# A change to a kernel

A Trainium2 kernel in Tile. Each change is traced through the code before it is run; then its result is given, and at the end why.

## The inputs

From the reference program:

~~~python
kernel_name = 'mk_recurrent_d2_jaxref_r8_4f5700'
~~~

The reference program's inputs, by name, type and shape:

~~~text
L0_attn_x: float32 [16, 256, 128]
L0_attn_Wq: float32 [128, 512]
L0_attn_Wk: float32 [128, 512]
L0_attn_Wv: float32 [128, 128]
L0_attn_Wg: float32 [128, 128]
L0_attn_Wgk1: float32 [128, 16]
L0_attn_Wgk2: float32 [16, 512]
L0_attn_bgk2: float32 [512]
L0_attn_Wo: float32 [128, 128]
L0_attn_gnw: float32 [32]
L0_ffn_Wg: float32 [8, 128]
L0_ffn_W1: float32 [8, 512, 128]
L0_ffn_b1: float32 [8, 512]
L0_ffn_Wo: float32 [128, 256]
L0_ffn_bo: float32 [128]
L1_attn_w_qkv: float32 [128, 384]
L1_attn_w_proj: float32 [128, 128]
L1_ffn_router_w: float32 [16, 128]
L1_ffn_router_bias: float32 [16]
L1_ffn_bank_mag: float32 [16, 128, 256]
L1_ffn_bank_freq: float32 [16, 128, 256]
L1_ffn_bank_phase: float32 [16, 256]
L1_ffn_bank_down: float32 [16, 256, 128]
L1_ffn_norm_w: float32 [128]
~~~

## The kernel

This version passes the check below. Parts that the changes do not touch are left out, as marked.

~~~python
import itertools
import math
from contextlib import ExitStack
import concourse.bass as bass
# ... lines 5 to 11 stand in the diff
AF = mybir.ActivationFunctionType
ALU = mybir.AluOpType
AX = mybir.AxisListType
PSUM = bass.MemoryType.PSUM
P = 128
D = 128
SEQ = 256
CH = 64
BT = 512
NTL = BT // P
NSQ = BT // SEQ
GH, DK, DV = 4, 128, 32
LOW = 16
E0, H0 = 8, 256
AH, AD = 16, 8
E1, H1 = 16, 256
CPB = 8
CP0 = 4
NCH1 = E1 * H1 // P
NT32 = 4096 // P
SLT0 = (2 * 4096 + E0 * (P - 1)) // P
# ... lines 33 to 40 stand in the diff
NEG = -3.0e38
INV2PI = 1.0 / (2.0 * math.pi)
TWOPI = 6.283185
MAGIC = 12582912.0
LN_EXP = "natural_log_exp_and_others"
TRIG = "silu_and_others"
def bc(ap, shape):
    return ap.to_broadcast(shape)
def ib(ap, n):
    s = list(ap.shape)
    return ap.unsqueeze(len(s)).to_broadcast(s + [n])
# ... lines 52 to 59 left out
):
    nc = tc.nc
    NT = x.shape[0]
    NB = NT // BT
    cst = ctx.enter_context(tc.tile_pool(name="cst", bufs=1, side="left"))
    xv = x.rearrange("(b t p) d -> b p t d", p=P, t=NTL)
    ov = out.rearrange("(b t p) d -> b p t d", p=P, t=NTL)
    xs = [cst.tile([P, NTL, D], F32, tag=f"x{b}", name=f"x{b}") for b in range(NB)]
    xnx = [cst.tile([P, NTL, DX], F32, tag=f"xnx{b}", name=f"xnx{b}") for b in range(NB)]
    xns = [t[:, :, 0:D] for t in xnx]
    xnTs = [cst.tile([P, BT], F32, tag=f"xnT{b}", name=f"xnT{b}") for b in range(NB)]
    s_sbs = xns
    nc.sync.dma_start(xs[0], xv[0])
    c0 = ctx.enter_context(ExitStack())
    w0p = c0.enter_context(tc.tile_pool(name="wl0", bufs=1, side="right"))
    sb_wq = w0p.tile([P, GH * DK], F32, name="sb_wq")
    sb_wk = w0p.tile([P, GH * DK], F32, name="sb_wk")
    sb_wvg = w0p.tile([P, 2 * D], F32, name="sb_wvg")
    sb_wgk1 = w0p.tile([P, GH * 32], F32, name="sb_wgk1")
    sb_wgk2 = w0p.tile([P, DK], F32, name="sb_wgk2")
    sb_wo = w0p.tile([P, D], F32, name="sb_wo")
# ... lines 81 to 103 left out
    ident = cst.tile([P, P], F32, name="ident")
    make_identity(nc, ident)
    upper = cst.tile([P, P], F32, name="upper")
    make_upper_triangular(nc, upper, val=1.0, diag=True)
    causal = cst.tile([P, P], F32, name="causal")
    make_causal_mask(nc, causal, mask_val=NEG)
    rev = cst.tile([P, 16], F32, name="rev")
    nc.gpsimd.iota(rev, pattern=[[-1, 16]], base=16, channel_multiplier=0, allow_small_or_imprecise_dtypes=True)
    enum = cst.tile([P, 16], F32, name="enum")
    nc.gpsimd.iota(enum, pattern=[[1, 16]], base=0, channel_multiplier=0, allow_small_or_imprecise_dtypes=True)
    hmask = cst.tile([P, 4], F32, name="hmask")
    nc.vector.tensor_reduce(
        hmask, ident.rearrange("p (r j d) -> p j r d", r=4, j=4), AX.XY, ALU.add
    )
    one16 = cst.tile([P, 1], F32, name="one16")
# ... lines 119 to 124 stand in the diff
    nc.gpsimd.memset(rmask, 1.0)
    nc.gpsimd.memset(rmask[:, 0 : 2 * BT : CH], 0.0)
    blk = w0p.tile([P, P], F32, name="blk")
    nc.gpsimd.memset(blk, 0.0)
    for h in range(GH):
        nc.gpsimd.memset(blk[h * DV : (h + 1) * DV, h * DV : (h + 1) * DV], 1.0 / DV)
    rm32 = cst.tile([P, E1 * NT32], F32, name="rm32")
    nc.gpsimd.memset(rm32, 1.0)
    nc.gpsimd.memset(rm32[:, 0 : E1 * NT32 : NT32], 0.0)
    ups = cst.tile([P, P], F32, name="ups")
    make_upper_triangular(nc, ups, val=1.0, diag=False)
# ... lines 136 to 147 left out
    padrows = [cst.tile([P, slt], F32, name=f"padrow{lay}") for lay, slt in ((0, SLT0), (1, SLT))]
    dram = ctx.enter_context(tc.tile_pool(name="dram", bufs=1, space=bass.MemoryType.DRAM))
    pad = cst.tile([P, DX], F32, name="pad")
    nc.vector.memset(pad, 0.0)
    xsds, yds, fills = [], [], []
    for lay, slt in ((0, SLT0), (1, SLT)):
        xsds.append(dram.tile([slt * P, DX], F32, name=f"xsd{lay}"))
        yds.append(dram.tile([2 * 4096 + slt * P, D], F32, name=f"yd{lay}"))
# ... lines 156 to 158 left out
    SYNC = mybir.DependencyInfo(mybir.DependencyClass.Sync, mybir.DependencyReason.DATA)
    bank = dram.tile([E1, P, WROW], F32, name="bank")
# ... lines 161 to 173 left out
    def rsqrt_(out_, var, mul, eps):
        nc.gpsimd.tensor_scalar(out_, var, mul, eps, ALU.mult, ALU.add)
        nc.gpsimd.tensor_tensor(out_, out_, mhalf[:, : out_.free_size()], ALU.pow)
    def layernorm_T(pool, ps, xb, xnT, xn):
        mv = pool.tile([P, NTL, 2], F32, tag="mv", name="mv")
        for t in range(NTL):
            st = pool.tile([P, 6], F32, tag="st", name="st")
            nc.vector.bn_stats(st, xb[:, t, :])
            nc.vector.bn_aggr(mv[:, t, :], st)
        rs = pool.tile([P, NTL], F32, tag="rs", name="rs")
        rsqrt_(rs, mv[:, :, 1], 1.0, 1e-5)
        pt = ps.tile([P, NTL, P], F32, tag="ps", name="pt")
        for t in range(NTL):
            nc.vector.tensor_scalar(
                xn[:, t, :], xb[:, t, :], mv[:, t, 0:1], rs[:, t : t + 1], ALU.subtract, ALU.mult
            )
            nc.tensor.transpose(pt[:, t, :], xn[:, t, :], ident)
        nc.scalar.copy(xnT, pt.rearrange("p t k -> p (t k)"))
    def top_one(pool, s, ne, oh, m):
        nc.vector.tensor_reduce(m, s, AX.X, ALU.max)
        cand = pool.tile([P, NT32, ne], F32, tag="rt_c", name="rt_c")
        nc.vector.tensor_tensor(cand, s, ib(m, ne), ALU.is_equal)
        nc.vector.tensor_tensor(
            cand, cand, bc(rev[:, 16 - ne : 16].unsqueeze(1), [P, NT32, ne]), ALU.mult
        )
# ... lines 199 to 205 stand in the diff
        tv1 = pool.tile([P, NT32], F32, tag="rt_t1", name="rt_t1")
        tv2 = pool.tile([P, NT32], F32, tag="rt_t2", name="rt_t2")
        ohs = [pool.tile([P, NT32, ne], F32, tag=f"rt_oh{c}", name=f"rt_oh{c}") for c in range(2)]
        if lay == 0:
            nc.vector.tensor_reduce(tv1, sc, AX.X, ALU.max)
            nc.vector.tensor_tensor(sc, sc, ib(tv1, ne), ALU.subtract)
            nc.scalar.activation(sc, sc, AF.Exp)
# ... lines 213 to 220 stand in the diff
            nc.vector.tensor_scalar(w1_, w1_, 1e-9, None, ALU.add)
            nc.vector.reciprocal(w2_, w1_)
            nc.vector.tensor_tensor(w1_, tv1, w2_, ALU.mult)
            nc.vector.tensor_tensor(w2_, tv2, w2_, ALU.mult)
        else:
            nc.vector.tensor_tensor(w2_, tv2, tv1, ALU.subtract)
            nc.scalar.activation(w2_, w2_, AF.Exp)
            nc.vector.tensor_scalar(w1_, w2_, 1.0, None, ALU.add)
            nc.vector.reciprocal(w1_, w1_)
            nc.vector.tensor_tensor(w2_, w2_, w1_, ALU.mult)
        yield
        msk = pool.tile([P, ne, NT32], F32, tag="rt_c", name="msk")
        nc.vector.tensor_tensor(msk.rearrange("p e n -> p n e"), ohs[0], ohs[1], ALU.add)
        cin = pool.tile([P, ne, NT32], F32, tag="rt_cin", name="cin")
        nc.vector.tensor_tensor_scan(
# ... lines 236 to 245 stand in the diff
        inc = pool.tile([P, ne], F32, tag="rt_inc", name="rt_inc")
        nc.vector.tensor_tensor_scan(inc, ones[:, :ne], nt, 0.0, ALU.mult, ALU.add)
        base = pool.tile([P, ne], F32, tag="rt_base", name="rt_base")
# ... lines 249 to 257 stand in the diff
        for c in range(2):
            nc.vector.tensor_tensor(ohs[c], slot.rearrange("p e n -> p n e"), ohs[c], ALU.mult)
            dsf = pool.tile([P, NT32], F32, tag="rt_d", name="rt_d")
            nc.vector.tensor_reduce(dsf, ohs[c], AX.X, ALU.add)
            di = cst.tile([P, NT32], I32, tag=f"rt_di{c}", name=f"rt_di{lay}{c}")
            nc.vector.tensor_copy(di, dsf)
            dst.append(di)
        yield
        ge = pool.tile([P, slt, ne], F32, tag="rt_ge", name="rt_ge")
# ... lines 267 to 281 left out
        yield
        for c in range(2):
            for b in range(NB):
                nc.gpsimd.tensor_copy(xnx[b][:, :, D:DX], ext[:, c, b * NTL : (b + 1) * NTL, :])
                for t in range(NTL):
                    put = nc.gpsimd.indirect_dma_start(
                        out=xsd, out_offset=bass.IndirectOffsetOnAxis(ap=dst[c][:, b * NTL + t : b * NTL + t + 1], axis=0),
                        in_=xnx[b][:, t, :], in_offset=None,
                    )
# ... lines 291 to 297 stand in the diff
        got = nc.sync.dma_start(xg, xsds[lay][j0 * P : (j0 + n) * P, :].rearrange("(j p) d -> p j d", p=P))
        for put in puts[lay]:
            tc.add_manual_dep(got.ins, put.name, SYNC, reason="rows in slots")
        if after is not None:
            tc.add_manual_dep(got.ins, after, SYNC, reason="behind the gated blocks")
# ... lines 303 to 317 stand in the diff
            r0 = c * 4096 + b * BT
            got = nc.sync.dma_start(gg[:, c], yds[lay][r0 : r0 + BT, :].rearrange("(t p) d -> p t d", p=P))
            for give in gives[lay]:
                tc.add_manual_dep(got.ins, give.name, SYNC, reason="results in rows")
        return gg
    def tile_expert(emap, j, ne):
        return nc.values_load(
            emap[0:1, j : j + 1], engines=[mybir.EngineType.SP], min_val=0, max_val=ne - 1,
            skip_runtime_bounds_check_because="clamped to the experts",
        )
    sc1 = cst.tile([P, NT32, E1], F32, name="sc1")
    emap0 = cst.tile([1, SLT0], I32, name="emap0")
    emap1 = cst.tile([1, SLT], I32, name="emap1")
    w1p = ctx.enter_context(tc.tile_pool(name="wl1", bufs=1, side="left"))
    sb_wr = w1p.tile([P, E1], F32, name="sb_wr")
# ... lines 333 to 338 stand in the diff
        hp = cg.enter_context(tc.tile_pool(name="ghp", bufs=2, side="right"))
        rt = cg.enter_context(tc.tile_pool(name="grt", bufs=1, side="right"))
        p2 = cg.enter_context(tc.tile_pool(name="gp2", bufs=2, space=PSUM))
        ps = cg.enter_context(tc.tile_pool(name="gps", bufs=3, space=PSUM))
        pa = cg.enter_context(tc.tile_pool(name="gpa", bufs=1, space=PSUM))
# ... lines 344 to 349 left out
        held, vcopies = {}, []
        sc0 = rt.tile([P, NT32, E0], F32, name="sc0")
        def scores(b, w, out_, ne, bias=None):
            pl = ps.tile([P, NTL, ne], F32, tag="ps", name="plg")
            for t in range(NTL):
                nc.tensor.matmul(pl[:, t, :], xnTs[b][:, t * P : (t + 1) * P], w, start=True, stop=True)
            o = out_[:, b * NTL : (b + 1) * NTL, :]
            if bias is None:
                nc.scalar.copy(o, pl)
            else:
                nc.vector.tensor_tensor(o, pl, bc(bias.unsqueeze(1), [P, NTL, ne]), ALU.add)
        def decays(b):
            xnT, s_sb = xnTs[b], s_sbs[b]
            p_low = ps.tile([P, BT], F32, tag="ps", name="p_low")
# ... lines 364 to 419 left out
            pv = ps.tile([P, NTL, D], F32, tag="ps", name="pv")
# ... lines 421 to 423 left out
            pg = ps.tile([P, BT], F32, tag="ps", name="pg")
# ... lines 425 to 433 left out
        def mixed(b):
            qg, kk, kg, v, sg, s_sb = held.pop(b)
            po = pa.tile([P, BT], F32, tag="po", name="po")
            for s in range(NSQ):
                for t in (2 * s, 2 * s + 1):
                    pA = ps.tile([P, GH, P], F32, tag="ps", name="pA")
# ... lines 440 to 443 left out
                pf = ps.tile([P, GH, P], F32, tag="ps", name="pf0")
# ... lines 445 to 466 left out
            sq = wk_.tile([P, BT], F32, tag="sq", name="sq")
            nc.scalar.activation(sq, po, AF.Square)
            pss = ps.tile([P, BT], F32, tag="ps", name="pss")
# ... lines 470 to 472 left out
            yT = wk_.tile([P, BT], F32, tag="sq", name="yT")
# ... lines 474 to 476 left out
            p_s = ps.tile([P, NTL, D], F32, tag="ps", name="p_s")
# ... lines 478 to 481 left out
        def experts0():
            for j0 in range(0, SLT0, CP0):
                n = min(CP0, SLT0 - j0)
                xg, di = slots_in(hp, "xg0", 0, j0, n, vcopies[min(FIRST + j0 * SPAN // SLT0, len(vcopies) - 1)].name)
                wts, nbs = [], []
                for j in range(j0, j0 + n):
                    reg = tile_expert(emap0, j, E0)
                    wt = hp.tile([P, 2 * H0], F32, tag="wt0", name="wt0", bufs=5)
# ... lines 490 to 494 left out
                pt = ps.tile([P, CP0, P], F32, tag="ps", name="pxt0")
# ... lines 496 to 501 left out
                for i0 in range(0, n, 2):
                    m = min(2, n - i0)
                    pf = p2.tile([P, 2, 4, P], F32, tag="p2", name="pf0")
# ... lines 505 to 525 left out
                    gts.append(gt)
                    yield
                pe = ps.tile([P, CP0, D], F32, tag="ps", name="pe0")
                for i in range(n):
                    for c in range(2):
                        nc.tensor.matmul(
                            pe[:, i, :], gts[i // 2][:, i % 2, c, :], sb_wo0[:, c, :], start=(c == 0), stop=(c == 1)
                        )
# ... lines 534 to 555 stand in the diff
            yield
        def gated():
            for b in range(NB + 1):
                both = [decays(b)] if b < NB else []
                both += [mixed(b - 1)] if b else []
                while both:
                    for g in list(both):
                        if next(g, both) is both:
                            both.remove(g)
                        else:
                            yield
        for _ in norms(0):
# ... lines 568 to 571 left out
        tiles = experts0()
        main = gated()
        for _ in main:
            for _ in range(2):
                if next(first, tiles) is tiles:
                    break
            done = len(vcopies) - 1 - FIRST
            if done >= 0:
                for _ in range(PACE):
                    next(tiles, None)
        for _ in first:
            pass
        for _ in tiles:
# ... lines 585 to 604 stand in the diff
        for name, c0_ in (("q", 0), ("k", D)):
            wa = kp.tile([P, 4, 32], F32, name=f"w{name}a")
            wb = kp.tile([P, 4, 32], F32, name=f"w{name}b")
            for w_, lo, n_, w0 in ((wa, 0, 24, c0_), (wb, 0, 8, c0_ + 12 * AD)):
                nc.vector.memset(w_, 0.0)
                nc.vector.tensor_copy(
                    w_[:, :, lo : lo + n_], sb_wqkv[:, w0 : w0 + 4 * n_].rearrange("p (s r) -> p s r", s=4)
                )
            sb_wqk.append((wa.rearrange("p s r -> p (s r)"), wb.rearrange("p s r -> p (s r)")))
        (wqA, wqB), (wkA, wkB) = sb_wqk
        mrow = kp.tile([P, 4], F32, name="mrow")
        nc.vector.tensor_reduce(
            mrow, ident.rearrange("p (s r) -> p r s", s=4)[:, 24:28, :], AX.X, ALU.add
        )
        qmask = kp.tile([P, 4], F32, name="qmask")
        nc.vector.tensor_tensor(qmask[:, 0:3], hmask[:, 0:3], mrow[:, 0:3], ALU.add)
        nc.vector.tensor_tensor(qmask[:, 3:4], hmask[:, 0:1], mrow[:, 3:4], ALU.add)
        identb = kp.tile([P, P], BF16, name="identb")
        nc.vector.tensor_copy(identb, ident)
# ... lines 624 to 630 stand in the diff
            nc.vector.memset(ng, 0.0)
            negms.append(ng)
        for i in range(2):
            va = kp.tile([P, NTL, 4, 32], F32, name=f"va{i}")
            vb = kp.tile([P, NTL, 4, 32], F32, name=f"vb{i}")
            nc.gpsimd.memset(va, 1.0)
            nc.gpsimd.memset(vb, 1.0)
            vas.append(va)
            vbs.append(vb)
        def attention():
            NQ = NT32
            kept, qms, prs, yxs, ys, yTs, mxs = ({} for _ in range(7))
            def setup(b):
                xnT = xnTs[b]
                qT, kT = [None, None], [None, None]
                km = wk_.tile([P, 3, BT], F32, tag="km", name="km")
                kept[b] = (qT, kT, km, vas[b % 2], vbs[b % 2])
                def q_part(i, w_):
                    pq = ps.tile([P, BT], F32, tag="ps", name="pq1")
# ... lines 650 to 652 left out
                def k_part(i, w_):
                    pk = ps.tile([P, BT], F32, tag="ps", name="pk1")
                    nc.tensor.matmul(pk, w_, xnT, start=True, stop=True)
                    kT[i] = wk_.tile([P, BT], F32, tag=f"kT{i}", name=f"kT{i}")
# ... lines 657 to 661 left out
                    pv = ps.tile([P, NTL, D], F32, tag="ps", name="pv1")
# ... lines 663 to 675 left out
            def scores_q(i, u, kt):
                b, t = i // NTL, i % NTL
                qT, kT, km, _, _ = kept[b]
                qi = t % 2
                tq = slice(t * P, (t + 1) * P)
                tk = slice((t - qi + kt) * P, (t - qi + kt + 1) * P)
                diag = kt == qi
                S = pS.tile([P, 2, 4, P], F32, tag="S", name="Sq")
                if diag:
                    for c in range(2):
                        nc.tensor.matmul(S[:, c], identb, mq, start=True, stop=False, skip_group_check=True)
                for part in range(2):
                    for c in range(2):
                        r = slice(32 * (2 * u + c), 32 * (2 * u + c) + 32)
                        out_, rhs = (
                            (S[:, c, 0:3, :], km[r, :, tk]) if part == 0 else (S[:, c, 3, :], kT[1][r, tk])
                        )
                        nc.tensor.matmul(out_, qT[part][r, tq], rhs, start=not diag, stop=True, skip_group_check=True)
                    yield
                ng = negms[i % 3][:, 2 * u : 2 * u + 2, 24:28]
                if diag and qi:
                    mxs[u] = wk_.tile([P, 2, 4], F32, tag="mx", name="mx", bufs=4)
                    nc.vector.tensor_reduce(mxs[u], S, AX.X, ALU.max, negate=True)
                else:
                    nc.vector.tensor_reduce(ng, S, AX.X, ALU.max, negate=True)
                    if qi:
                        nc.vector.tensor_tensor(ng, ng, mxs.pop(u), ALU.min)
            def scores_k(i, u, kt, after):
                b, t = i // NTL, i % NTL
                _, kT, _, _, _ = kept[b]
                qi, qm = t % 2, qms[i]
                if kt not in prs.setdefault(i, {}):
                    prs[i][kt] = wk_.tile([P, 4, 4, P], F32, tag="pr", name="pr", bufs=3)
# ... lines 709 to 732 stand in the diff
                    gens = [g for g in gens if next(g, g) is not g]
            def queries(i):
                b, t = i // NTL, i % NTL
                tq = slice(t * P, (t + 1) * P)
                ng = negms[i % 3].rearrange("p s r -> p (s r)")
                pq = ps.tile([P, 2, P], F32, tag="ps", name="pqm")
                nc.tensor.matmul(pq, ng, ident2, start=True, stop=False, skip_group_check=True)
                nc.tensor.matmul(pq[:, 0, :], wqA, xnTs[b][:, tq], start=False, stop=True, skip_group_check=True)
                nc.tensor.matmul(pq[:, 1, :], wqB, xnTs[b][:, tq], start=False, stop=True, skip_group_check=True)
                qm = wk_.tile([P, 4, P], F32, tag="qm", name="qm")
# ... lines 743 to 747 left out
            def weighted(i):
                b, t = i // NTL, i % NTL
                _, _, _, va, vb = kept[b]
                qi, pr = t % 2, prs.pop(i)
# ... lines 752 to 764 left out
            def normed(i):
                b, t = i // NTL, i % NTL
                yt = yxs.pop(i)
                pt = ps.tile([P, 4, P], F32, tag="ps", name="pyt1")
# ... lines 769 to 780 left out
            def turned(b):
                yf = ys.pop(b).rearrange("p t j s d -> p t (j s d)")
                pt = ps.tile([P, NTL, P], F32, tag="ps", name="pyT1")
                for t in range(NTL):
                    nc.tensor.transpose(pt[:, t, :], yf[:, t, :], ident)
                yTs[b] = wk_.tile([P, NTL, P], F32, tag="yT", name="yT1", bufs=1)
                nc.scalar.copy(yTs[b], pt)
            def projected(b):
                yT = yTs.pop(b)
                p_s = ps.tile([P, NTL, D], F32, tag="ps", name="p_s1")
                for t in range(NTL):
                    nc.tensor.matmul(p_s[:, t, :], yT[:, t, :], sb_wproj, start=True, stop=True)
                nc.scalar.copy(s_sbs[b], p_s)
            for f in setup(0):
                yield 0, f
            for i in range(NQ + 6):
                fill = []
                if 0 <= i - 1 < NQ:
                    fill.append(lambda i=i: queries(i - 1))
                if 0 <= i - 3 < NQ:
                    fill.append(lambda i=i: weighted(i - 3))
                if 0 <= i - 4 < NQ:
                    fill.append(lambda i=i: normed(i - 4))
                if i >= 8 and i % NTL == 0:
                    fill.insert(0, lambda i=i: turned(i // NTL - 2))
                if i >= 8 and i % NTL == 1:
                    fill.insert(0, lambda i=i: projected(i // NTL - 2))
                if i % NTL == 2 and i // NTL + 1 < NB:
                    pend = setup(i // NTL + 1)
                    fill += [pend.pop(0) for _ in range(2)]
                if i % NTL == 3 and i // NTL + 1 < NB:
                    fill += pend
                if i < NQ + 2:
                    qi = i % 2
# ... lines 815 to 821 stand in the diff
                        for f in fill[:k]:
                            yield 0, f
                        del fill[:k]
                for f in fill:
# ... lines 826 to 838 stand in the diff
                xgT = hp.tile([P, 4, P], F32, tag="xgT", name="xgT", bufs=3)
# ... lines 840 to 897 stand in the diff
                        nc.tensor.matmul(
                            pe[:, i - i0, :], ths[i // 2][:, 2 * (i % 2) + c, :],
                            wts[i][:, 2 * H1 + c * D : 2 * H1 + (c + 1) * D], start=(c == 0), stop=(c == 1),
                        )
# ... lines 902 to 974 stand in the diff
    a = {k: np.asarray(v) for k, v in i.items()}
    arr = {
        "x": a["L0_attn_x"].reshape(-1, D),
        "wq": a["L0_attn_Wq"],
        "wk": a["L0_attn_Wk"],
        "wvg": np.concatenate([a["L0_attn_Wv"], a["L0_attn_Wg"]], axis=1),
        "wgk1": a["L0_attn_Wgk1"],
        "wgk2b": np.concatenate([a["L0_attn_Wgk2"], a["L0_attn_bgk2"][None, :]], axis=0),
# ... lines 983 to 1015 left out
~~~

## The check

Each version is built for the chip and then run in the instruction-level simulator with its race detector on. The run must end, and the outputs must be finite and agree with the reference within bounds. A version can fail by a data race, a semaphore race, a deadlock, NaN or inf, wrong values, a read of memory that it has not written, or a refusal by the build. The simulator fills memory that was never written with NaN and refuses most reads of bytes that still belong to an earlier tile. Tile gives a tile its slot at its first write; tiles of one tag take their slots in the order in which the code first writes them, while other ready work may be reordered; a deadlock over slots is found when the kernel is built.

## Change 1, to the kernel above

~~~diff
--- before.py
+++ after.py
@@ -5,7 +5,7 @@
 import concourse.tile as tile
 from concourse import mybir
 from concourse._compat import with_exitstack
-from concourse.masks import make_causal_mask, make_identity, make_upper_triangular
+from concourse.masks import make_causal_mask, make_identity, make_lower_triangular, make_upper_triangular
 F32 = mybir.dt.float32
 I32 = mybir.dt.int32
 BF16 = mybir.dt.bfloat16
@@ -33,8 +33,7 @@
 SLT = (2 * 4096 + E1 * (P - 1)) // P
 DX = D + 2
 WROW = 2 * H1 + 2 * D + 2
-AHEAD = 9
-FILL = 3
+FILL = 2
 FIRST = 2
 SPAN = 5
 PACE = 1
@@ -119,6 +118,8 @@
     nc.vector.tensor_reduce(one16, ident.rearrange("p (s r) -> p r s", s=4)[:, LOW : LOW + 1, :], AX.X, ALU.add)
     eps5 = cst.tile([P, 1], F32, name="eps5")
     nc.gpsimd.memset(eps5, 1e-5)
+    eps6 = cst.tile([P, 1], F32, name="eps6")
+    nc.gpsimd.memset(eps6, 1e-6)
     mhalf = cst.tile([P, 16], F32, name="mhalf")
     nc.gpsimd.memset(mhalf, -0.5)
     rmask = w0p.tile([P, 2 * BT], F32, name="rmask")
@@ -199,7 +200,7 @@
         cm = pool.tile([P, NT32], F32, tag="rt_m", name="rt_m")
         nc.vector.tensor_reduce(cm, cand, AX.X, ALU.max)
         nc.vector.tensor_tensor(oh, cand, ib(cm, ne), ALU.is_equal)
-    def route(pool, ps, sc, ne, slt, lay, emap):
+    def route(pool, ps, sc, ne, slt, lay, emap, tag="ps"):
         xsd = xsds[lay]
         w_ = pool.tile([P, 2, NT32], F32, tag="rt_w", name="rt_w")
         w1_, w2_ = w_[:, 0, :], w_[:, 1, :]
@@ -213,8 +214,10 @@
             nc.vector.tensor_reduce(tv1, sc, AX.X, ALU.add)
             nc.vector.reciprocal(tv1, tv1)
             nc.vector.tensor_tensor(sc, sc, ib(tv1, ne), ALU.mult)
+        yield
         top_one(pool, sc, ne, ohs[0], tv1)
         nc.vector.scalar_tensor_tensor(sc, ohs[0], -2.0 if lay == 0 else NEG, sc, ALU.mult, ALU.add)
+        yield
         top_one(pool, sc, ne, ohs[1], tv2)
         if lay == 0:
             nc.vector.tensor_tensor(w1_, tv1, tv2, ALU.add)
@@ -236,10 +239,11 @@
             cin.rearrange("p e n -> p (e n)"), rm32[:, : ne * NT32], msk.rearrange("p e n -> p (e n)"), 0.0,
             ALU.mult, ALU.add,
         )
-        pc = ps.tile([P, ne], F32, tag="ps", name="pc")
+        pc = ps.tile([P, ne], F32, tag=tag, name="pc")
         nc.tensor.matmul(pc, ones, cin[:, :, NT32 - 1], start=True, stop=True)
         cnt = pool.tile([P, ne], F32, tag="rt_cnt", name="rt_cnt")
         nc.vector.tensor_copy(cnt, pc)
+        yield
         nt = pool.tile([P, ne], F32, tag="rt_nt", name="rt_nt")
         nc.vector.tensor_scalar(nt, cnt, 63.5, 1.0 / P, ALU.add, ALU.mult)
         nc.vector.tensor_scalar(nt, nt, MAGIC, MAGIC, ALU.add, ALU.subtract)
@@ -249,9 +253,10 @@
         nc.vector.tensor_tensor(base, inc, nt, ALU.subtract)
         nc.vector.tensor_scalar(base, base, float(P), None, ALU.mult)
         nc.vector.tensor_tensor(cin, cin, msk, ALU.subtract)
-        rk = ps.tile([P, ne, NT32], F32, tag="ps", name="rk")
+        rk = ps.tile([P, ne, NT32], F32, tag=tag, name="rk")
         nc.tensor.matmul(rk, ups, msk, start=True, stop=False)
         nc.tensor.matmul(rk, ones, cin, start=False, stop=True)
+        yield
         slot = pool.tile([P, ne, NT32], F32, tag="rt_cin", name="slot")
         nc.vector.tensor_tensor(slot, rk, ib(base, NT32), ALU.add)
         dst = []
@@ -291,7 +296,10 @@
                     tc.declare_no_dep(put.ins, group=f"puts{lay}", reason="rows of different slots")
                     tc.add_to_no_dep_group(f"puts{lay}", put.ins)
                     puts[lay].append(put.ins)
-                yield
+                    if lay and t % 2:
+                        yield
+                if not lay:
+                    yield
     puts, gives = ([], []), ([], [])
     def slots_in(pool, tag, lay, j0, n, after=None):
         xg = pool.tile([P, n, DX], F32, tag=tag, name=tag)
@@ -303,15 +311,14 @@
         di = pool.tile([P, n], I32, tag=tag + "i", name=tag + "i")
         nc.vector.tensor_tensor(di, xg[:, :, D], padrows[lay][:, j0 : j0 + n], ALU.add)
         return xg, di
-    def slots_out(og, di, lay, n):
-        for i in range(n):
-            give = nc.gpsimd.indirect_dma_start(
-                out=yds[lay], out_offset=bass.IndirectOffsetOnAxis(ap=di[:, i : i + 1], axis=0),
-                in_=og[:, i, :], in_offset=None,
-            )
-            tc.declare_no_dep(give.ins, group=f"gives{lay}", reason="results of different rows")
-            tc.add_to_no_dep_group(f"gives{lay}", give.ins)
-            gives[lay].append(give.ins)
+    def slot_out(og, di, lay, i):
+        give = nc.gpsimd.indirect_dma_start(
+            out=yds[lay], out_offset=bass.IndirectOffsetOnAxis(ap=di[:, i : i + 1], axis=0),
+            in_=og[:, i, :], in_offset=None,
+        )
+        tc.declare_no_dep(give.ins, group=f"gives{lay}", reason="results of different rows")
+        tc.add_to_no_dep_group(f"gives{lay}", give.ins)
+        gives[lay].append(give.ins)
     def results(pool, lay, b, tag="gg"):
         gg = pool.tile([P, 2, NTL, D], F32, tag=tag, name="gg")
         for c in range(2):
@@ -333,6 +340,15 @@
     sb_br = w1p.tile([P, E1], F32, name="sb_br")
     nc.sync.dma_start(sb_wr, wr)
     nc.gpsimd.dma_start(sb_br, br.partition_broadcast(P))
+    sb_wqkv = w1p.tile([P, 3 * D], F32, name="sb_wqkv")
+    sb_wproj = w1p.tile([P, D], F32, name="sb_wproj")
+    sb_nw = w1p.tile([P, D], F32, name="sb_nw")
+    nc.sync.dma_start(sb_wqkv, wqkv)
+    wpa = wproj[0 : 12 * AD, :].rearrange("(s j d) c -> j s d c", s=4, d=AD)
+    for j in range(3):
+        nc.sync.dma_start(sb_wproj[32 * j : 32 * j + 32, :], wpa[j])
+    nc.sync.dma_start(sb_wproj[96:P, :], wproj[12 * AD :, :])
+    nc.gpsimd.dma_start(sb_nw, normw.partition_broadcast(P))
     with ExitStack() as cg:
         big = cg.enter_context(tc.tile_pool(name="gbig", bufs=2, side="right"))
         wk_ = cg.enter_context(tc.tile_pool(name="gwk", bufs=2, side="right"))
@@ -534,22 +550,9 @@
                 og = hp.tile([P, CP0, D], F32, tag="og0", name="og0")
                 nc.vector.tensor_tensor(og[:, :n, :], pe[:, :n, :], bc(sb_bo.unsqueeze(1), [P, n, D]), ALU.add)
                 nc.vector.tensor_tensor(og[:, :n, :], og[:, :n, :], ib(xg[:, :, D + 1], D), ALU.mult)
-                slots_out(og, di, 0, n)
+                for i in range(n):
+                    slot_out(og, di, 0, i)
                 yield
-        def combine(b):
-            gg = results(rt, 0, b)
-            acc = hp.tile([P, NTL, D], F32, tag="acc", name="acc", bufs=1)
-            nc.vector.tensor_tensor(acc, gg[:, 0], gg[:, 1], ALU.add)
-            sl = hp.tile([P, NTL, D], F32, tag="sl", name="sl", bufs=1)
-            nc.scalar.activation(sl, acc, AF.Exp, scale=-1.0)
-            nc.scalar.activation(sl, sl, AF.Ln, bias=1.0)
-            nc.scalar.activation(sl, sl, AF.Exp, scale=-1.0)
-            nc.vector.tensor_tensor(sl, sl, acc, ALU.mult)
-            nc.vector.tensor_tensor(sl, sl, s_sbs[b], ALU.mult)
-            nc.vector.tensor_tensor(xs[b], xs[b], sl, ALU.add)
-            layernorm_T(wk_, ps, xs[b], xnTs[b], xns[b])
-            scores(b, sb_wr, sc1, E1, sb_br)
-            yield
         def norms(b):
             layernorm_T(wk_, ps, xs[b], xnTs[b], xns[b])
             scores(b, sb_wg0, sc0, E0)
@@ -585,20 +588,8 @@
             pass
         for i, copy_ in enumerate(late):
             tc.add_manual_dep(copy_.ins, vcopies[3 + i // 2].name, SYNC, reason="after the loads")
-        for b in range(NB):
-            for _ in combine(b):
-                pass
     c0.close()
     scale = 1.0 / math.sqrt(AD)
-    sb_wqkv = w1p.tile([P, 3 * D], F32, name="sb_wqkv")
-    sb_wproj = w1p.tile([P, D], F32, name="sb_wproj")
-    sb_nw = w1p.tile([P, D], F32, name="sb_nw")
-    nc.sync.dma_start(sb_wqkv, wqkv)
-    wpa = wproj[0 : 12 * AD, :].rearrange("(s j d) c -> j s d c", s=4, d=AD)
-    for j in range(3):
-        nc.sync.dma_start(sb_wproj[32 * j : 32 * j + 32, :], wpa[j])
-    nc.sync.dma_start(sb_wproj[96:P, :], wproj[12 * AD :, :])
-    nc.gpsimd.dma_start(sb_nw, normw.partition_broadcast(P))
     with ExitStack() as c1:
         kp = c1.enter_context(tc.tile_pool(name="l1keep", bufs=1))
         sb_wqk = []
@@ -624,7 +615,11 @@
         mq = kp.tile([P, P], BF16, name="mq")
         nc.vector.tensor_copy(mq, causal)
         ident2 = bc(ident.unsqueeze(1), [P, 2, P])
-        mq = bc(mq.unsqueeze(1), [P, 4, P])
+        causT = kp.tile([P, P], F32, name="causT")
+        make_lower_triangular(nc, causT, val=NEG, diag=False)
+        mk = kp.tile([P, P], BF16, name="mk")
+        nc.vector.tensor_copy(mk, causT)
+        mq, mk = (bc(m.unsqueeze(1), [P, 4, P]) for m in (mq, mk))
         negms, vas, vbs = [], [], []
         for i in range(3):
             ng = kp.tile([P, 4, 32], F32, name=f"negm{i}")
@@ -709,24 +704,29 @@
                 pr = prs[i][kt][:, 2 * u : 2 * u + 2]
                 tk = slice((t - qi + kt) * P, (t - qi + kt + 1) * P)
                 S = pS.tile([P, 2, 4, P], F32, tag="S", name="Sk")
+                adds = kt == qi and not busy["experts"]
+                if adds:
+                    for c in range(2):
+                        nc.tensor.matmul(S[:, c], identb, mk, start=True, stop=False, skip_group_check=True)
                 for part in range(2):
                     for c in range(2):
                         r = slice(32 * (2 * u + c), 32 * (2 * u + c) + 32)
                         j = slice(0, 3) if part == 0 else slice(3, 4)
                         nc.tensor.matmul(
-                            S[:, c, j, :], kT[part][r, tk], qm[r, j, :], start=True, stop=True, skip_group_check=True
+                            S[:, c, j, :], kT[part][r, tk], qm[r, j, :], start=not adds, stop=True,
+                            skip_group_check=True,
                         )
                     yield
                 def exps():
                     nc.scalar.activation(pr, S, AF.Exp, scale=scale)
-                    if kt == qi:
+                    if kt == qi and not adds:
                         pr_ = pr.rearrange("p s j q -> p (s j) q")
                         nc.gpsimd.affine_select(
                             pr_, pr_, pattern=[[0, 8], [1, P]], compare_op=ALU.is_ge, fill=0.0, base=0,
                             channel_multiplier=-1,
                         )
                 after.append(exps)
-            def scores(i, i2, u, kt, after):
+            def both(i, i2, u, kt, after):
                 gens = [scores_q(i, u, kt)] if i < NQ else []
                 gens += [scores_k(i2, 1 - u, kt, after)] if 0 <= i2 < NQ else []
                 while gens:
@@ -815,7 +815,7 @@
                     units = [(u, kt) for kt in range(qi, -1, -1) for u in range(2)]
                     for n, (u, kt) in enumerate(units):
                         after = []
-                        yield 0, lambda: scores(i, i - 2, u, kt, after)
+                        yield 0, lambda: both(i, i - 2, u, kt, after)
                         for f in after:
                             yield 1, f
                         k = -(-len(fill) // (len(units) - n))
@@ -826,13 +826,58 @@
                     yield 0, f
                 qms.pop(i - 2, None)
                 yield 2, None
-        def experts(tiles, regs, fill):
-            j0 = tiles[0]
-            xg, di = slots_in(hp, "xg", 1, j0, len(tiles))
-            wts, vs, ths = [], [], []
-            xgTs = []
-            for i0 in range(0, len(tiles), 4):
-                n4 = min(4, len(tiles) - i0)
+        def combined(b):
+            gg = results(cmb, 0, b)
+            acc = cmb.tile([P, NTL, D], F32, tag="acc", name="acc", bufs=2)
+            nc.vector.tensor_tensor(acc, gg[:, 0], gg[:, 1], ALU.add)
+            sl = cmb.tile([P, NTL, D], F32, tag="sl", name="sl", bufs=2)
+            nc.scalar.activation(sl, acc, AF.Exp, scale=-1.0)
+            nc.scalar.activation(sl, sl, AF.Ln, bias=1.0)
+            nc.scalar.activation(sl, sl, AF.Exp, scale=-1.0)
+            nc.vector.tensor_tensor(acc, acc, s_sbs[b], ALU.mult)
+            yield
+            nc.vector.tensor_tensor(sl, sl, acc, ALU.mult)
+            nc.vector.tensor_tensor(xs[b], xs[b], sl, ALU.add)
+            mv = cmb.tile([P, NTL, 2], F32, tag="mv", name="mv", bufs=2)
+            for t in range(NTL):
+                st = cmb.tile([P, 6], F32, tag="st", name="st", bufs=2)
+                nc.vector.bn_stats(st, xs[b][:, t, :])
+                nc.vector.bn_aggr(mv[:, t, :], st)
+            rs = cmb.tile([P, NTL], F32, tag="rs", name="rs", bufs=2)
+            nc.scalar.activation(rs, mv[:, :, 1], AF.Ln, bias=eps5)
+            nc.scalar.activation(rs, rs, AF.Exp, scale=-0.5)
+            yield
+            pt = pf_.tile([P, NTL, P], F32, tag="pf", name="pt1")
+            for t in range(NTL):
+                nc.vector.tensor_scalar(
+                    xns[b][:, t, :], xs[b][:, t, :], mv[:, t, 0:1], rs[:, t : t + 1], ALU.subtract, ALU.mult
+                )
+                nc.tensor.transpose(pt[:, t, :], xns[b][:, t, :], ident)
+            nc.scalar.copy(xnTs[b], pt.rearrange("p t k -> p (t k)"))
+            yield
+            pl = pf_.tile([P, NTL, E1], F32, tag="pf", name="plg1")
+            for t in range(NTL):
+                nc.tensor.matmul(pl[:, t, :], xnTs[b][:, t * P : (t + 1) * P], sb_wr, start=True, stop=True)
+            nc.vector.tensor_tensor(
+                sc1[:, b * NTL : (b + 1) * NTL, :], pl, bc(sb_br.unsqueeze(1), [P, NTL, E1]), ALU.add
+            )
+            yield
+        def slots(j0, n):
+            wts = []
+            for j in range(j0, j0 + n):
+                reg = tile_expert(emap1, j, E1)
+                wt = hp.tile([P, WROW], F32, tag="wt", name="wt", bufs=CPB + 1)
+                nc.sync.dma_start(wt, bank[bass.ds(reg, 1)].rearrange("e p w -> p (e w)"))
+                wts.append(wt)
+            xg = hp.tile([P, n, DX], F32, tag="xg", name="xg")
+            got = nc.sync.dma_start(xg, xsds[1][j0 * P : (j0 + n) * P, :].rearrange("(j p) d -> p j d", p=P))
+            for put in puts[1]:
+                tc.add_manual_dep(got.ins, put.name, SYNC, reason="rows in slots")
+            return wts, xg
+        def experts(j0, n, wts, xg, fill):
+            vs, ths, xgTs = [], [], []
+            for i0 in range(0, n, 4):
+                n4 = min(4, n - i0)
                 pt = pf_.tile([P, 4, P], F32, tag="pf", name="pxt")
                 for i in range(n4):
                     nc.tensor.transpose(pt[:, i, :], xg[:, i0 + i, 0:D], ident)
@@ -840,58 +885,60 @@
                 nc.scalar.copy(xgT[:, 0:n4, :], pt[:, 0:n4, :])
                 xgTs.append(xgT)
                 fill(1)
-            for i, j in enumerate(tiles):
-                wt = hp.tile([P, WROW], F32, tag="wt", name="wt", bufs=CPB + 1)
-                nc.sync.dma_start(wt, bank[bass.ds(regs[j], 1)].rearrange("e p w -> p (e w)"))
-                wts.append(wt)
-            for i0 in range(0, len(tiles), 2):
-                n2 = min(2, len(tiles) - i0)
+            for i0 in range(0, n, 2):
+                m = 2 * min(2, n - i0)
                 pf = pf_.tile([P, 4, P], F32, tag="pf", name="pf")
-                for k in range(2 * n2):
+                for k in range(m):
                     i, c = i0 + k // 2, k % 2
                     nc.tensor.matmul(
                         pf[:, k, :], wts[i][:, c * P : (c + 1) * P], xgTs[i // 4][:, i % 4, :], start=True, stop=True
                     )
                 z = hp.tile([P, 4, P], F32, tag="z", name="z", bufs=2)
-                n = 2 * n2
-                nc.scalar.activation(z[:, :n, :], pf[:, :n, :], AF.Abs)
-                nc.scalar.activation(z[:, :n, :], z[:, :n, :], AF.Exp, scale=-1.0)
-                nc.scalar.activation(z[:, :n, :], z[:, :n, :], AF.Ln, bias=1.0)
-                nc.vector.scalar_tensor_tensor(z[:, :n, :], pf[:, :n, :], 0.0, z[:, :n, :], ALU.max, ALU.add)
+                nc.scalar.activation(z[:, :m, :], pf[:, :m, :], AF.Abs)
+                nc.scalar.activation(z[:, :m, :], z[:, :m, :], AF.Exp, scale=-1.0)
+                nc.scalar.activation(z[:, :m, :], z[:, :m, :], AF.Ln, bias=1.0)
+                fill(1)
+                nc.vector.scalar_tensor_tensor(z[:, :m, :], pf[:, :m, :], 0.0, z[:, :m, :], ALU.max, ALU.add)
                 v = hp.tile([P, 4, P], F32, tag="v", name="vt", bufs=CPB // 2 + 1)
-                for k in range(n):
-                    nc.vector.tensor_scalar(
-                        v[:, k, :], z[:, k, :], INV2PI, wts[i0 + k // 2][:, WROW - 2 + k % 2 : WROW - 1 + k % 2],
-                        ALU.mult, ALU.add,
+                for i in range(m // 2):
+                    ks = slice(2 * i, 2 * i + 2)
+                    nc.vector.scalar_tensor_tensor(
+                        v[:, ks, :], z[:, ks, :], INV2PI, ib(wts[i0 + i][:, WROW - 2 :], P), ALU.mult, ALU.add
                     )
-                nc.vector.tensor_scalar(z[:, :n, :], v[:, :n, :], MAGIC, MAGIC, ALU.add, ALU.subtract)
-                nc.vector.tensor_tensor(v[:, :n, :], v[:, :n, :], z[:, :n, :], ALU.subtract)
+                nc.vector.tensor_scalar(z[:, :m, :], v[:, :m, :], MAGIC, MAGIC, ALU.add, ALU.subtract)
+                nc.vector.tensor_tensor(v[:, :m, :], v[:, :m, :], z[:, :m, :], ALU.subtract)
                 vs.append(v)
-                fill(FILL)
+                fill(FILL - 1)
             nc.scalar.preload_act_table_set(TRIG)
-            for i0 in range(0, len(tiles), 2):
-                n = 2 * min(2, len(tiles) - i0)
+            for i0 in range(0, n, 2):
+                m = 2 * min(2, n - i0)
                 pm = pf_.tile([P, 4, P], F32, tag="pf", name="pm")
-                for k in range(n):
+                for k in range(m):
                     i, c = i0 + k // 2, k % 2
                     nc.tensor.matmul(
                         pm[:, k, :], wts[i][:, H1 + c * P : H1 + (c + 1) * P], xgTs[i // 4][:, i % 4, :],
                         start=True, stop=True,
                     )
                 th = hp.tile([P, 4, P], F32, tag="th", name="th", bufs=CPB // 2 + 1)
-                nc.scalar.activation(th[:, :n, :], pm[:, :n, :], AF.Tanh)
+                nc.scalar.activation(th[:, :m, :], pm[:, :m, :], AF.Tanh)
                 ths.append(th)
                 fill(1, False)
-            for i0 in range(0, len(tiles), 2):
-                n = 2 * min(2, len(tiles) - i0)
+            for i0 in range(0, n, 2):
+                m = 2 * min(2, n - i0)
+                v = vs[i0 // 2]
+                nc.scalar.activation(v[:, :m, :], v[:, :m, :], AF.Sin, scale=TWOPI)
+            nc.scalar.preload_act_table_set(LN_EXP)
+            fill(1)
+            for i0 in range(0, n, 2):
+                m = 2 * min(2, n - i0)
                 v, th = vs[i0 // 2], ths[i0 // 2]
-                nc.scalar.activation(v[:, :n, :], v[:, :n, :], AF.Sin, scale=TWOPI)
-                nc.vector.tensor_tensor(th[:, :n, :], th[:, :n, :], v[:, :n, :], ALU.mult)
-            nc.scalar.preload_act_table_set(LN_EXP)
-            og = hp.tile([P, len(tiles), D], F32, tag="og", name="og", bufs=1)
-            for i0 in range(0, len(tiles), 4):
-                n4 = min(4, len(tiles) - i0)
-                fill(2)
+                nc.vector.tensor_tensor(th[:, :m, :], th[:, :m, :], v[:, :m, :], ALU.mult)
+            di = hp.tile([P, n], I32, tag="xgi", name="xgi")
+            nc.vector.tensor_tensor(di, xg[:, :, D], padrows[1][:, j0 : j0 + n], ALU.add)
+            og = hp.tile([P, n, D], F32, tag="og", name="og", bufs=1)
+            for i0 in range(0, n, 4):
+                n4 = min(4, n - i0)
+                fill(1)
                 pe = pf_.tile([P, 4, D], F32, tag="pf", name="pe1")
                 for i in range(i0, i0 + n4):
                     for c in range(2):
@@ -902,73 +949,86 @@
                 nc.vector.tensor_tensor(
                     og[:, i0 : i0 + n4, :], pe[:, 0:n4, :], ib(xg[:, i0 : i0 + n4, D + 1], D), ALU.mult
                 )
-            slots_out(og, di, 1, len(tiles))
-        def finish(b):
+                given.extend((og, di, i) for i in range(i0, i0 + n4))
+        def give(k):
+            for og, di, i in given[:k]:
+                slot_out(og, di, 1, i)
+            del given[:k]
+        def finished(b):
             gg = results(wk_, 1, b, "km")
+            yield
             acc = wk_.tile([P, NTL, D], F32, tag="qT0", name="acc1")
             nc.vector.tensor_tensor(acc, gg[:, 0], gg[:, 1], ALU.add)
             sq = wk_.tile([P, NTL, D], F32, tag="kT0", name="sq1")
-            nc.vector.tensor_tensor(sq, acc, acc, ALU.mult)
             ss = wk_.tile([P, NTL], F32, tag="ss", name="ss1")
-            nc.vector.tensor_reduce(ss, sq, AX.X, ALU.add)
-            rs = wk_.tile([P, NTL], F32, tag="rso", name="rso1")
-            rsqrt_(rs, ss, 1.0 / D, 1e-6)
+            for t in range(NTL):
+                nc.scalar.activation(sq[:, t, :], acc[:, t, :], AF.Square, accum_out=ss[:, t : t + 1])
+            nc.scalar.activation(ss, ss, AF.Ln, bias=eps6, scale=1.0 / D)
+            nc.scalar.activation(ss, ss, AF.Exp, scale=-0.5)
+            yield
             for t in range(NTL):
                 nc.vector.scalar_tensor_tensor(
-                    acc[:, t, :], acc[:, t, :], rs[:, t : t + 1], sb_nw, ALU.mult, ALU.mult
+                    acc[:, t, :], acc[:, t, :], ss[:, t : t + 1], sb_nw, ALU.mult, ALU.mult
                 )
             nc.scalar.activation(sq, acc, AF.Exp, scale=-1.0)
             nc.scalar.activation(sq, sq, AF.Ln, bias=1.0)
             nc.scalar.activation(sq, sq, AF.Exp, scale=-1.0)
             nc.vector.tensor_tensor(acc, acc, s_sbs[b], ALU.mult)
+            yield
             nc.vector.tensor_tensor(sq, sq, acc, ALU.mult)
             nc.vector.tensor_tensor(sq, xs[b], sq, ALU.add)
             nc.sync.dma_start(ov[b], sq)
-        rt = c1.enter_context(ExitStack())
-        rtp = rt.enter_context(tc.tile_pool(name="rt1", bufs=1))
-        rps = rt.enter_context(tc.tile_pool(name="rt1ps", bufs=2, space=PSUM))
-        with tc.manual_schedule(engines={mybir.EngineType.Activation, mybir.EngineType.PE}):
-            nc.scalar.preload_act_table_set(LN_EXP)
-            for _ in route(rtp, rps, sc1, E1, SLT, 1, emap1):
-                pass
-            rt.close()
-            wk_ = c1.enter_context(tc.tile_pool(name="l1wk", bufs=2))
-            hp = c1.enter_context(tc.tile_pool(name="l1h", bufs=2))
-            pS = c1.enter_context(tc.tile_pool(name="l1pS", bufs=2, space=PSUM))
-            ps = c1.enter_context(tc.tile_pool(name="l1ps", bufs=1, space=PSUM))
-            pp = c1.enter_context(tc.tile_pool(name="l1pp", bufs=1, space=PSUM))
-            pf_ = c1.enter_context(tc.tile_pool(name="l1pf", bufs=2, space=PSUM))
-            pieces = attention()
-            ahead = []
-            def fill(n, exps=True):
-                k = 0
-                while k < n:
-                    kind, f = ahead.pop() if ahead else next(pieces, (3, None))
-                    if kind == 3:
-                        return False
-                    if kind == 1 and not exps:
-                        ahead.append((kind, f))
-                        return True
-                    if f is not None:
-                        f()
-                    k += kind == 0
-                return True
-            steps = 0
-            while steps < AHEAD:
-                kind, f = next(pieces)
+            yield
+        def staged(gens, lag=1):
+            gens, live = list(gens), []
+            while gens or live:
+                if gens:
+                    live.append(gens.pop(0))
+                live = [g for g in live if next(g, g) is not g]
+                yield
+        wk_ = c1.enter_context(tc.tile_pool(name="l1wk", bufs=2))
+        pS = c1.enter_context(tc.tile_pool(name="l1pS", bufs=2, space=PSUM))
+        ps = c1.enter_context(tc.tile_pool(name="l1ps", bufs=1, space=PSUM))
+        pp = c1.enter_context(tc.tile_pool(name="l1pp", bufs=1, space=PSUM))
+        pf_ = c1.enter_context(tc.tile_pool(name="l1pf", bufs=2, space=PSUM))
+        pieces, ahead, given, busy = attention(), [], [], {"experts": False}
+        def fill(n, exps=True):
+            k = 0
+            while k < n:
+                give(1)
+                kind, f = ahead.pop() if ahead else next(pieces, (3, None))
+                if kind == 3:
+                    return False
+                if kind == 1 and not exps:
+                    ahead.append((kind, f))
+                    return True
                 if f is not None:
                     f()
-                steps += kind == 2
-            regs = [None] * SLT
-            for j0 in range(0, SLT, CPB):
-                tiles = list(range(j0, min(j0 + CPB, SLT)))
-                for j in tiles:
-                    regs[j] = tile_expert(emap1, j, E1)
-                experts(tiles, regs, fill)
-            while fill(1):
+                k += kind == 0
+            return True
+        ET = mybir.EngineType
+        with tc.manual_schedule(engines={ET.Activation, ET.PE, ET.DVE, ET.Pool, ET.SP}):
+            nc.scalar.preload_act_table_set(LN_EXP)
+            with tc.tile_pool(name="cmb", bufs=1) as cmb:
+                for i, _ in enumerate(staged([combined(b) for b in range(NB)])):
+                    if i >= 4:
+                        fill(4)
+                for _ in route(cmb, pf_, sc1, E1, SLT, 1, emap1, "pf"):
+                    fill(1)
+            hp = c1.enter_context(tc.tile_pool(name="l1h", bufs=2))
+            batches = [(j0, min(CPB, SLT - j0)) for j0 in range(0, SLT, CPB)]
+            busy["experts"] = True
+            got = slots(*batches[0])
+            for k, (j0, n) in enumerate(batches):
+                experts(j0, n, *got, fill)
+                if k + 1 < len(batches):
+                    got = slots(*batches[k + 1])
+            give(len(given))
+            ends = staged([finished(b) for b in range(NB)])
+            while fill(3):
+                next(ends, None)
+            for _ in ends:
                 pass
-            for b in range(NB):
-                finish(b)
 _OUT = ((16, 256, 128), "float32")
 def _laid_out(i):
     import numpy as np
~~~

### Trace

**Step 1. The hunks in order.**
- Imports: `make_lower_triangular` is added. `AHEAD` goes, and `FILL` drops from 3 to 2.
- `eps6`: one [P,1] tile in `cst`.
- `route`: a `tag` argument for `pc` and `rk`, and more yields. The put loop yields at odd `t` for layer 1.
- `slots_out` becomes `slot_out`, one row-tile per call.
- `sb_wqkv`, `sb_wproj` and `sb_nw` load earlier, in `w1p`. `combine` leaves the `cg` block.
- `causT` and `mk` are added. `scores_k` may add `mk` in PSUM. `scores` is renamed `both`.
- `combined` runs as a staged generator in pool `cmb`. `slots` and `experts` are split, and gives are queued in `given`.
- `finished` is staged, on tags "km", "qT0" and "kT0" of `wk_`.
- `manual_schedule` now also covers DVE, Pool and SP. The tail is `while fill(3): next(ends, None)`.

**Step 2. Mask by matmul.** `S[:, c]` is one 2 KiB bank. The `mk` matmul with `start=True` writes all 512 columns, then the parts use `start=not adds`, which is False. The Trainium skill's PSUM page says a first matmul clears the bank's bits and later ones accumulate where bits are set. Rows are keys and columns queries, so strictly lower NEG masks q<k, as `affine_select` did. Nothing wrong here.

**Step 3. `combined` slots.** Does any ring run short? `acc` and `sl` (bufs=2) are written in stage 0 and last read in stage 1. `mv` and `rs` (bufs=2) go from stage 1 to stage 2. `staged` advances older generators first, so each reader precedes the next but one writer. `gg` (bufs=1) is written and read inside stage 0. `s_sbs[b]`, which is `xns[b]`, is read in stage 0 and overwritten in stage 2. The order holds.

**Step 4. Can attention overwrite `xns[0]` before route has put it?** `combined` has four yields and NB=8, so `staged` takes steps 0..11. `if i >= 4: fill(4)` gives 8×4=32 pieces. Route shows seven yields before the put loop, and the loop has 2×8×2=32. The last c=1, b=0 puts come after 32+7+16+1=56 pieces.

`projected(0)` is queued at i=9. Taking five setup pieces (two q, two k, one v; the list itself is left out), i=0..8 with setup(0) add to 5+2+5+5+9+5+7+7+10+6=61. `projected(0)` is then the 63rd piece. The put precedes it, and with four setup pieces the margin still holds (about 60).

**Step 5. `og` with bufs=1.** Eight entries of `given` must be issued before the next `og` is first written. `fill` calls `give(1)` on each trip, even when pieces run out or an exp blocks. Before that write there are 2+8+4+1+1=16 calls. `xg` has two slots and `wt` nine, and `slots` for the next batch follows every reader of the last. This part is sound.

**Step 6. How much attention remains when `experts` ends?** Total kind-0 pieces:
- setup: 8×5=40.
- units for i<34: 17×(2+4)=102.
- queries, weighted, normed: 96.
- turned and projected: 16.

Sum: 254. For comparison, the old code did i=0..8 ahead (61), then 2+12+4=18 per batch plus some in tanh, so its experts nearly used everything and `while fill(1)` ran before any `finish`.

New consumption: 32+39=71 before the experts. SLT=10224//128=79, which makes ten batches. Each calls `fill(1)` twice after transposes, 4×(1+1)=8 in the softplus loop, 1 after Sin and 2 before `pe`, so 13. The four `fill(1, False)` stop at the first kind 1. The piece order is unit, exp, filler, unit, exp, so a batch gets about 0 to 2 there, not 4. That is about 137 for the experts, 208 in all, and about 46 remain. Even if every tanh call counted, 13 would remain.

**Step 7. Where is attention then?** Counting back: i=37:1, 36:1, 35:1, 34:2, 33:7, 32:6, 31:7, 30:5, 29:8, 28:6, 27:10. The running totals are 1, 2, 3, 5, 12, 18, 25, 30, 38, 44, 54. So 46 left means the end of i=27. Batch b=7 (i=28..31) is still to be scored. `scores_q` reads `qT` and `km` of `kept[7]` up to i=31, and `scores_k` reads `kT` of `kept[7]` up to i=33, because `i2 = i - 2`.

**Step 8. The tail's slots.** `kT{i}` is `wk_.tile(..., tag=f"kT{i}")` in a bufs=2 pool. After setup(7) the two slots of "kT0" hold b=6 and b=7. The tail goes:
- Step 0, after 3 pieces: `finished(0)` loads `gg` into a "km" slot. km(6) is done after i=27, so this is possible.
- Step 1, after 6 pieces, about 40 left, in i=28: `sq` with tag "kT0" is first written by ACT Square. kT0(6) is still read by `scores_k` for tile 27 at i=29, and kT0(7) later still.
- Step 2, after 9 pieces, about 37 left: `finished(1)` needs a second `sq`. `finished(0)` keeps its own until stage 3, which is step 3. The other slot is kT0(7), with readers up to i=33.

Could other work run first to free the slot? `with tc.manual_schedule(engines={ET.Activation, ET.PE, ET.DVE, ET.Pool, ET.SP})` fixes program order on all of them. ACT stands at the Square. The PE matmuls that would release kT0 come after S tiles from the 2-slot `pS`, which `exps` on ACT must empty, and those exps stand behind the Square. That is a cycle.

**Step 9. Is it sensitive to the count?** For step 2 to be safe, kT0(7) must be finished nine pieces into the tail, so at most about 16 pieces may remain. The estimate is 46. Four setup pieces instead of five would give about 38. Unprinted yields in route's left-out lines (267 to 281) would have to supply some twenty to thirty more. "qT0" tightens likewise: its printed writer is `acc`, and the q tiles' tag line is left out, so the finding rests on "kT0".

**Step 10. Second fault behind it.** `finished(b)` reads `s_sbs[b]` in stage 2, at step b+2, after 3(b+3) pieces. For b=7 that is 30 pieces with about 16 left, yet `projected(7)` is the very last piece. It would read the old `xns[7]`, giving finite wrong values.

**Step 11. Weighing.** The slot cycle is met when the kernel is built, before any value is computed, and it holds on every schedule, since order is fixed. The stale `s_sbs` read would show only if the slots did not block. The remaining doubt is the left-out piece counts. The forecast is a deadlock found by the build, around the first "kT0" tiles of `finished`.

Verdict before the run: it deadlocks (chance of passing: 10 in 100).

### Result

The version deadlocked.

~~~text
DeadlockException: Deadlock detected!
Tile sq1_9037 (needed by I-9039, InstActivation from kernel.py::965) is waiting for a slot of tag 'kT0' of pool 'l1wk' (bufs=2); all of that tag's slots are held by kT0_7844, kT0_8694.
Tile gg_9103 (needed by I-9104, InstDMACopy from kernel.py::326) is waiting for a slot of tag 'km' of pool 'l1wk' (bufs=2); all of that tag's slots are held by gg_9045, km_8507.
Tile Sk_9076 (needed by I-9077, InstMatmult from kernel.py::715) is waiting for a slot of tag 'S' of pool 'l1pS' (bufs=2); all of that tag's slots are held by Sk_9054, Sq_9071.
If the tiles on a line above must be live at the same time, raise bufs= for their tag or give some of them another tag.
  line 1072, in kernel: with tile.TileContext(nc) as tc:
~~~

## Trying a fix

Steps 8 and 10 found both faults. `sq1_9037` wants `kT0`, held by `kT0_7844` and `kT0_8694`; its Square blocks the `exps` that would free `Sk_9054`, so `Sk_9076` waits as well, and `gg_9103` waits behind `gg_9045` and `km_8507`. `finished` needs slots attention no longer holds, and each block's projection first.

~~~diff
--- before.py
+++ after.py
@@ -787,4 +787,5 @@
                 nc.scalar.copy(yTs[b], pt)
             def projected(b):
+                busy["blocks"] += 1
                 yT = yTs.pop(b)
                 p_s = ps.tile([P, NTL, D], F32, tag="ps", name="p_s1")
@@ -956,9 +957,9 @@
             del given[:k]
         def finished(b):
-            gg = results(wk_, 1, b, "km")
-            yield
-            acc = wk_.tile([P, NTL, D], F32, tag="qT0", name="acc1")
+            gg = results(hp, 1, b, "xg")
+            yield
+            acc = hp.tile([P, NTL, D], F32, tag="v", name="acc1", bufs=CPB // 2 + 1)
             nc.vector.tensor_tensor(acc, gg[:, 0], gg[:, 1], ALU.add)
-            sq = wk_.tile([P, NTL, D], F32, tag="kT0", name="sq1")
+            sq = hp.tile([P, NTL, D], F32, tag="th", name="sq1", bufs=CPB // 2 + 1)
             ss = wk_.tile([P, NTL], F32, tag="ss", name="ss1")
             for t in range(NTL):
@@ -992,5 +993,5 @@
         pp = c1.enter_context(tc.tile_pool(name="l1pp", bufs=1, space=PSUM))
         pf_ = c1.enter_context(tc.tile_pool(name="l1pf", bufs=2, space=PSUM))
-        pieces, ahead, given, busy = attention(), [], [], {"experts": False}
+        pieces, ahead, given, busy = attention(), [], [], {"experts": False, "blocks": 0}
         def fill(n, exps=True):
             k = 0
@@ -1026,6 +1027,9 @@
             give(len(given))
             ends = staged([finished(b) for b in range(NB)])
+            steps = 0
             while fill(3):
-                next(ends, None)
+                if steps < busy["blocks"] + 2:
+                    next(ends, None)
+                    steps += 1
             for _ in ends:
                 pass
~~~

All readers of `xg`, `v` and `th` precede the tail, so their slots can be freed without attention. `gg` takes 4096 bytes of a 4160-byte `xg` slot; `acc` and `sq` take 2048 each, as `v` and `th` do, so no pool grows. Step s reads `s_sbs[s - 2]`, and the gate admits it only once s - 1 projections are written. The remaining risk is an unrelated fault behind the deadlock, such as a left-out count in `route` or a bound on values. Chance of passing: 82 in 100.

The patched version passed the check.

The pass confirms that moving the borrowed tiles and gating the steps suffices in the simulator; the patched version was not run on a chip. The patch cures the fault and keeps the interleaved tail. It gives up steps of `ends` that come before their projection. The gate was not tested alone, so the stale read of Step 10 is not proven by any run. `ss` of `finished` stays in `wk_`; whether attention uses that tag stands in left-out lines, but the build of the patched version found no deadlock.

## Why change 1 failed

The deciding rule is the stated slot rule joined to fixed engine order: a tile's first write needs a slot whose last reader does not stand behind that write. It comes from the code's ring sizes and from `manual_schedule`.

Before the change, `while fill(1):` drained attention before any `finish(b)`, so the same tags were free and every projection was written.

On a chip. The build stops while the instructions are being ordered, so no program exists and nothing reaches a chip.

The trace in hindsight. Step 8 decided it. The message shows the held slots and the full `pS`; that the exps stand behind the Square is read from the code.

The block came at the tail's step 1, on the first `sq`. Step 8 had that hold ("kT0(6) is still read"), but Step 9 tested only the later step 2.

Step 9's "at most about 16 pieces may remain" is slightly high by its own rule, that the last reader is issued before the borrower: after the last unit of i=33 five pieces follow, so 9+5=14. By the same rule step 1 allows 6+31=37.

The 46 of Step 6 rests on a guessed setup list, unprinted route yields and a guessed tanh share. The result confirms only that too much was left.

Step 10's early read of `s_sbs[b]` was never reached in a run. The patched version excludes it, because the test on `busy["blocks"]` holds each step back until its block is projected.

To carry over. When a tail stage is interleaved with a pipeline it used to follow, and it borrows that pipeline's tags under a fixed engine order, count the pieces still to run. Check that no last reader of a borrowed slot has to wait, through engine order or through another slot, for the borrower's first write, and that every result the borrower's stage reads is written earlier in the code.
